# A change to a kernel

A Trainium2 kernel in raw Bass. Each change is traced through the code before it is run; then its result is given, and at the end why.

## The inputs

From the reference program:

~~~python
kernel_name = 'mk_conv_preact_d2_conv_nchw768_32eb48'
~~~

The reference program's inputs, by name, type and shape:

~~~text
x: float32 [2, 768, 64, 64]
L0_conv_in_proj_w: float32 [1536, 768]
L0_conv_conv_w: float32 [1536, 1, 3, 3]
L0_conv_conv_b: float32 [1536]
L0_conv_x_proj_w: float32 [56, 1536]
L0_conv_dt_w: float32 [1, 1536, 48]
L0_conv_dt_b: float32 [1, 1536]
L0_conv_A_log: float32 [1, 1536, 4]
L0_conv_D_param: float32 [1, 1536]
L0_conv_ln_g: float32 [1536]
L0_conv_ln_b: float32 [1536]
L0_conv_out_proj_w: float32 [768, 1536]
L1_conv_W_qkv: float32 [768, 768]
L1_conv_W_out: float32 [768, 768]
L1_conv_temp: float32 [12, 1]
~~~

## The kernel

This version passes the check below. Parts that the changes do not touch are left out, as marked.

~~~python
from contextlib import ExitStack
import concourse.bass as bass
# ... lines 3 to 8 stand in the diff
EXPSET = "natural_log_exp_and_others"
def wait(eng, sem, value):
    if value > 0:
        eng.wait_ge(sem, value)
def group_norm_scale(vec, pe, act, nc, s, stats, nstat, tmp, psum, quad, eps, scale, bias):
    own, dev, mean_g, var_g = tmp[:, 0:2], tmp[:, 2:3], tmp[:, 3:4], tmp[:, 4:5]
    lg, half = tmp[:, 5:6], tmp[:, 6:7]
    v, p, a = s
    def vector_steps(v0, p0, a0):
        nc.vector.bn_aggr(own, stats.rearrange("p n s -> p (n s)")).then_inc(v, 1)
        vec.wait_ge(p, p0 + 1)
        nc.vector.tensor_copy(mean_g, psum[:, 0:1]).then_inc(v, 1)
        vec.wait_ge(v, v0 + 2)
        nc.vector.tensor_sub(dev, own[:, 0:1], mean_g).then_inc(v, 1)
        vec.wait_ge(v, v0 + 3)
        nc.vector.tensor_mul(dev, dev, dev).then_inc(v, 1)
# ... lines 25 to 27 left out
        nc.vector.tensor_scalar(var_g, psum[:, 1:2], eps, None, ALU.add).then_inc(v, 1)
        vec.wait_ge(a, a0 + 2)
        nc.vector.tensor_mul(lg, half, half).then_inc(v, 1)
        vec.wait_ge(v, v0 + 7)
        nc.vector.tensor_mul(lg, lg, var_g).then_inc(v, 1)
        vec.wait_ge(v, v0 + 8)
        nc.vector.tensor_scalar(lg, lg, -0.5, 1.5, ALU.mult, ALU.add).then_inc(v, 1)
        vec.wait_ge(v, v0 + 9)
        nc.vector.tensor_mul(scale, lg, half).then_inc(v, 1)
        vec.wait_ge(v, v0 + 10)
        nc.vector.tensor_scalar(bias, mean_g, scale, -1.0, ALU.mult, ALU.mult).then_inc(v, 1)
    def tensor_steps(v0, p0, a0):
        pe.wait_ge(v, v0 + 1)
        nc.tensor.matmul(psum[:, 0:1], quad, own[:, 0:1], start=True, stop=True).then_inc(p, 1)
        pe.wait_ge(v, v0 + 5)
        nc.tensor.matmul(psum[:, 1:2], quad, dev, start=True, stop=True).then_inc(p, 1)
    def scalar_steps(v0, p0, a0):
        act.wait_ge(v, v0 + 6)
        nc.scalar.activation(lg, var_g, ACT.Ln).then_inc(a, 1)
        act.wait_ge(a, a0 + 1)
        nc.scalar.activation(half, lg, ACT.Exp, scale=-0.5).then_inc(a, 1)
    return vector_steps, tensor_steps, scalar_steps
GN_V, GN_P, GN_A = 11, 2, 2
def build(nc, x, win, wout, xpw, dtw, cw, cols, alog, wqkv, wo2, temp, quad_d, pick_d, sel_d, selb_d,
          ident_d, out):
    B, C, H, W = x.shape
    T = H * W
    ROWS = 8
    N = ROWS * W
    CPB = H // ROWS
    NCH = B * CPB
    XT = C // P
    K = win.shape[0]
    NT = NCH * K
    R = dtw.shape[0]
    NS = 4
    PW = W + 2
    XTR = x.rearrange("b (p t) h w -> b p t (h w)", t=XT)
    OUTR = out.rearrange("b (p t) h w -> b p t (h w)", t=XT)
# ... lines 67 to 72 stand in the diff
        quad = sbk("quad", [P, P])
        gsc = sbk("gsc", [P, 2 * B])
        gbi = sbk("gbi", [P, 2 * B])
# ... lines 76 to 82 stand in the diff
        layer0(nc, shared)
        layer1(nc, shared)
def layer0(nc, g):
    (B, C, T, N, ROWS, W, CPB, NCH, XT, K, NT, R, NS, PW) = (
        g[n] for n in "B C T N ROWS W CPB NCH XT K NT R NS PW".split())
    XTR, x1_d, woc_d, bc_d = g["XTR"], g["x1_d"], g["woc_d"], g["bc_d"]
    quad, gsc, gbi, stats1, gtmp = g["quad"], g["gsc"], g["gbi"], g["stats1"], g["gtmp"]
    DI = K * P
    with ExitStack() as ctx:
        def sb(name, shape):
            return ctx.enter_context(nc.sbuf_tensor(name, shape, F32))
        cwt = sb("conv_w", [P, K, 9])
        colt = sb("cols", [P, 5, K])
        At = sb("A", [P, K * NS])
        xpt = sb("xproj_w", [P, K, R + 2 * NS])
        dtt = sb("dt_w", [64 + R, DI // 2])
# ... lines 99 to 102 left out
        with ExitStack() as c0:
            NXR = 4
            xs = c0.enter_context(nc.sbuf_tensor("xstage", [P, NXR, T], F32))
            stats0 = c0.enter_context(nc.sbuf_tensor("stats0", [P, B, CPB * XT, 6], F32))
            wst = c0.enter_context(nc.sbuf_tensor("wstage", [P, K, C], F32))
            wsg = c0.enter_context(nc.sbuf_tensor("wscaled", [P, K, C], F32))
            avg = c0.enter_context(nc.sbuf_tensor("avg", [P, P], F32))
            pm = c0.enter_context(nc.psum_tensor("pm", [P, 2, 512], F32))
            pb = c0.enter_context(nc.psum_tensor("pb", [P, 512], F32))
            pg = c0.enter_context(nc.psum_tensor("pg", [P, 512], F32))
            s_par = c0.enter_context(nc.semaphore("s_par"))
            s_wst = c0.enter_context(nc.semaphore("s_wst"))
            s_xs = [c0.enter_context(nc.semaphore(f"s_xs{n}")) for n in range(NXR)]
            s_st = c0.enter_context(nc.semaphore("s_st"))
            s_gv = c0.enter_context(nc.semaphore("s_gv"))
            s_gp = c0.enter_context(nc.semaphore("s_gp"))
            s_ga = c0.enter_context(nc.semaphore("s_ga"))
            s_set = c0.enter_context(nc.semaphore("s_set"))
            s_wsg = c0.enter_context(nc.semaphore("s_wsg"))
            s_cm = c0.enter_context(nc.semaphore("s_colmean"))
            s_bmp = c0.enter_context(nc.semaphore("s_bmp"))
            s_cen = c0.enter_context(nc.semaphore("s_cen"))
            s_wod = c0.enter_context(nc.semaphore("s_wod"))
            s_A = c0.enter_context(nc.semaphore("s_A"))
            H2 = C // 2
            params = [(cwt[:], g["cw"]), (colt[:], g["cols"]), (At[:], g["alog"]), (xpt[:], g["xpw"]),
                      (dtt[0:R, :], g["dtw"][:, 0:DI // 2]), (dtt[64:64 + R, :], g["dtw"][:, DI // 2:DI]),
                      (quad[:], g["quad_d"]), (pick[:], g["pick_d"])]
            NB = T // 512
            with nc.Block() as block:
                @block.sync
                def _(sp):
                    for dst, src in params:
                        sp.dma_start(dst, src).then_inc(s_par, 16)
                    for n in range(B * XT):
                        b, t = divmod(n, XT)
                        wait(sp, s_st, NB * (n - NXR + 1))
                        sp.dma_start(xs[:, n % NXR, :], XTR[b, :, t, :]).then_inc(s_xs[n % NXR], 16)
# ... lines 141 to 143 left out
                    for m in range(XT):
                        sp.dma_start(woc_d[m], wsg[:, :, m * P:(m + 1) * P]).then_inc(s_wod, 16)
                    sp.wait_ge(s_wod, 16 * XT)
                def steps(b):
                    return group_norm_scale(nc.vector, nc.tensor, nc.scalar, nc, (s_gv, s_gp, s_ga),
                                            stats0[:, b], NB * XT, gtmp, pg, quad[:], 1e-5,
                                            gsc[:, b:b + 1], gbi[:, b:b + 1])
                @block.vector
                def _(vec):
                    nc.vector.memset(avg[:], 1.0 / DI).then_inc(s_set, 1)
                    nc.vector.memset(ones32[:], 1.0).then_inc(s_set, 1)
                    for n in range(B * XT):
                        b, t = divmod(n, XT)
# ... lines 157 to 160 left out
                    vec.wait_ge(s_par, 16 * len(params))
                    vec.wait_ge(s_st, NB * B * XT)
                    for b in range(B):
                        v0, p0, a0 = b * GN_V, b * GN_P, b * GN_A
                        wait(vec, s_gv, v0)
                        steps(b)[0](v0, p0, a0)
# ... lines 167 to 173 left out
                    nc.vector.tensor_copy(bm[:], pb[:, 0:XT]).then_inc(s_set, 1)
                @block.scalar
                def _(act):
                    nc.scalar.preload_act_table_set(EXPSET)
                    act.wait_ge(s_par, 16 * len(params))
# ... lines 179 to 182 left out
                    for k in range(K):
                        nc.scalar.activation(wsg[:, k, :], wst[:, k, :], ACT.Copy,
                                             scale=lng[:, k:k + 1]).then_inc(s_wsg, 1)
# ... lines 186 to 188 left out
                def _(pe):
                    pe.wait_ge(s_set, 1)
                    pe.wait_ge(s_wsg, K)
                    for h in range(2):
                        for k in range(K):
                            last = nc.tensor.matmul(pm[:, h, 0:H2], avg[:], wsg[:, k, h * H2:(h + 1) * H2],
                                                    start=(k == 0), stop=(k == K - 1))
                        last.then_inc(s_cm, 1)
                    for m in range(XT):
                        for k in range(K):
                            last = nc.tensor.matmul(pb[:, m:m + 1], wst[:, k, m * P:(m + 1) * P],
                                                    lnb[:, k:k + 1], start=(k == 0), stop=(k == K - 1))
                    last.then_inc(s_bmp, 1)
                    for b in range(B):
                        steps(b)[1](b * GN_V, b * GN_P, b * GN_A)
        NW, NO, NV, NX, NG = 2, 2, 3, 2, 3
        NU = 3 * K + 4
        HALF = K // 2
        WR = sb("win_ring", [P, NW, XT, P])
        OR = sb("wout_ring", [P, NO, HALF, P])
# ... lines 209 to 213 left out
        XN = sb("xn", [P, XT, N + W])
# ... lines 215 to 229 left out
        def ps(name, shape):
            return ctx.enter_context(nc.psum_tensor(name, shape, F32))
# ... lines 232 to 235 left out
        def sem(name):
            return ctx.enter_context(nc.semaphore(name))
        s_win = [sem(f"s_win{n}") for n in range(NW)]
        s_wor = [sem(f"s_wor{n}") for n in range(NO)]
        s_xin, s_bw, s_b, s_c = sem("s_xin"), sem("s_bw"), [sem("s_b0"), sem("s_b1")], sem("s_c")
        s_xrl = [sem(f"s_xrl{n}") for n in range(NX)]
        s_xrs = [sem(f"s_xrs{n}") for n in range(NX)]
        (s_xn, s_inp, s_row, s_rowev, s_vev, s_hin, s_hout, s_tap0, s_tap, s_silu, s_xp, s_xd, s_dt,
# ... lines 244 to 246 left out
         s_zero, s_wp, s_wm, s_oa) = (sem("q_" + n) for n in (
# ... lines 248 to 280 left out
        def cols_of(c):
            k = c % CPB
            lo = 0 if k == 0 else (ROWS * k + 1) * W
            hi = T if k == CPB - 1 else (ROWS * (k + 1) + 1) * W
# ... lines 285 to 292 left out
        def load_x(eng, c):
            lo, hi = cols_of(c)
            wait(eng, s_inp, K * c)
            eng.dma_start(XN[:, :, 0:hi - lo], XTR[c // CPB, :, :, lo:hi]).then_inc(s_xin, 16)
        with nc.Block() as block:
# ... lines 298 to 354 left out
            def _(pe):
                def in_proj(i):
                    c, j = divmod(i, K)
                    lo, hi = cols_of(c)
# ... lines 359 to 363 left out
                    if c % CPB == 0:
                        off = W
                        for t in range(XT):
                            last = nc.tensor.matmul(p_in[:, 0:W], WR[:, i % NW, t, :], XN[:, t, 0:W],
# ... lines 368 to 371 left out
                    for t in range(XT):
                        last = nc.tensor.matmul(p_in[:, 0:n], WR[:, i % NW, t, :], XN[:, t, off:off + n],
                                                start=(t == 0), stop=(t == XT - 1))
                    last.then_inc(s_inp, 1)
                for S in range(SLOTS):
# ... lines 377 to 385 left out
                    if c is not None:
# ... lines 387 to 391 left out
                        for k in range(h * HALF, (h + 1) * HALF):
                            last = nc.tensor.matmul(p_op[:], OR[:, e % NO, k - h * HALF, :], ucol(c * K + k),
# ... lines 394 to 411 left out
                    for q in range(3):
# ... lines 413 to 417 left out
                        for k in range(4 * q, 4 * q + 4):
                            last = nc.tensor.matmul(p_ms[0:R + 2 * NS, :], xpt[:, k, :], ucol(c * K + k),
# ... lines 420 to 433 left out
            def _(act):
                nc.scalar.preload_act_table_set(EXPSET)
                act.wait_ge(s_pad, 1)
                def load_norm(c):
                    lo, hi = cols_of(c)
# ... lines 439 to 443 left out
                def decay(i, n):
# ... lines 445 to 447 left out
                    nc.scalar.activation(decays[e % NDA], RR[:, i % 2, :], ACT.Exp,
                                         scale=At[:, j * NS + n:j * NS + n + 1]).then_inc(s_da, 1)
# ... lines 450 to 468 left out
                for S in range(SLOTS):
# ... lines 470 to 513 left out
                    if c is not None:
                        act.wait_ge(s_mean, c + 1)
                        nc.scalar.activation(MS[:], p_ms[:], ACT.Square).then_inc(s_msq, 1)
# ... lines 517 to 521 left out
                    if i is not None:
# ... lines 523 to 528 left out
                        nc.scalar.activation(rows(p_cv[:]), win_view(i, 1, 1), ACT.Identity,
                                             bias=convb[:, j:j + 1], scale=cwt[:, j, 4:5]).then_inc(s_tap0, 1)
                    c = chunk_at(S, S_LN + 1)
                    if c is not None:
# ... lines 533 to 536 left out
                        nc.scalar.activation(RS[:], RS[:], ACT.Exp, scale=-0.5).then_inc(s_rs0, 1)
                    c = chunk_at(S, S_LN - 1)
                    if c is not None:
                        act.wait_ge(s_ln, K * (c + 1))
                        nc.scalar.activation(LS[:], p_ln[:], ACT.Copy).then_inc(s_ls, 1)
# ... lines 542 to 544 left out
            def _(pool):
# ... lines 546 to 548 left out
                for S in range(SLOTS):
                    i = tile(S, L_Y)
                    if i is not None:
                        gi = G[:, i % NG]
                        pool.wait_ge(s_cm, i + 1)
                        nc.gpsimd.tensor_tensor(gi[:, 0:2], gi[:, 0:2], gi[:, 2:4], ALU.add).then_inc(s_ns1, 1)
                    i = tile(S, L_CH)
                    if i is not None:
# ... lines 557 to 559 left out
                        nc.gpsimd.tensor_tensor(TM[:], EE[:], TM[:], ALU.subtract).then_inc(s_w1, 1)
                        nc.gpsimd.tensor_tensor(RR[:, h, :], RR[:, h, :], LL[:], ALU.add).then_inc(s_w3, 1)
                        pool.wait_ge(s_w1, i + 1)
                        pool.wait_ge(s_w3, i + 1)
                        nc.gpsimd.tensor_tensor(RR[:, h, :], RR[:, h, :], TM[:], ALU.add).then_inc(s_delta, 1)
                        pool.wait_ge(s_delta, i + 1)
                        wait(pool, s_dbu, i)
                        nc.gpsimd.tensor_tensor(DU[:], RR[:, h, :], ucol(i), ALU.mult).then_inc(s_du, 1)
# ... lines 568 to 570 left out
                        nc.gpsimd.tensor_tensor(G[:, i % NG], DU[:].unsqueeze(1).broadcast_to([P, NS, N]),
                                                BB[:, c % 2], ALU.mult).then_inc(s_dbu, 1)
# ... lines 573 to 579 left out
                    if c is not None:
                        pool.wait_ge(s_var, c + 1)
                        nc.gpsimd.tensor_scalar(MS[:], MS[:], 0.0, 1e-5, ALU.max, ALU.add).then_inc(s_vare, 1)
                        pool.wait_ge(s_rs0, c + 1)
                        for q, (o, a, b2) in enumerate(((LS, RS, RS), (LS, LS, MS), (LS, None, None), (RS, RS, LS))):
# ... lines 585 to 588 left out
                            else:
                                op = nc.gpsimd.tensor_tensor(o[:], a[:], b2[:], ALU.mult)
                            op.then_inc(s_nt if q < 3 else s_rstd, 1)
            @block.vector
            def _(vec):
                def scan(i, n):
                    c, j = divmod(i, K)
# ... lines 596 to 603 left out
                    nc.vector.tensor_tensor_scan(gn, decays[e % NDA], gn, init, ALU.mult, ALU.add)\
# ... lines 605 to 608 left out
                def times_c(i):
# ... lines 610 to 612 left out
                    nc.vector.tensor_tensor(gi, gi, CB[:], ALU.mult).then_inc(s_cm, 1)
                def tap(i, q):
                    dy, dx = TAPS[q]
                    c, j = divmod(i, K)
# ... lines 617 to 621 left out
                    if q == len(TAPS) - 1:
                        dst = ucol(i)
                        if i >= NU:
                            cf, jf = divmod(i - NU, K)
                            vec.wait_ge(s_op, 2 * XT * cf + 2 * XT - (1 if jf < HALF else 0))
                    nc.vector.scalar_tensor_tensor(rows(dst), win_view(i, dy, dx),
                                                   cwt[:, j, 3 * dy + dx:3 * dy + dx + 1],
                                                   rows(p_cv[:]), ALU.mult, ALU.add).then_inc(s_tap, 1)
                def skip_add(i):
                    vec.wait_ge(s_ns1, i + 1)
                    vec.wait_ge(s_du, i + 1)
                    nc.vector.scalar_tensor_tensor(ucol(i), ucol(i), Dp[:, i % K:i % K + 1], G[:, i % NG, 0, :],
                                                   ALU.mult, ALU.add).then_inc(s_ns2, 1)
                def last_add(i):
                    vec.wait_ge(s_ns2, i + 1)
                    nc.vector.tensor_tensor(ucol(i), ucol(i), G[:, i % NG, 1, :], ALU.add).then_inc(s_y, 1)
                def scale_out(r):
                    vec.wait_ge(s_op, 2 * r + 2)
                    vec.wait_ge(s_rstd, r // XT + 1)
                    nc.vector.tensor_tensor(p_op[:], p_op[:], RS[:], ALU.mult).then_inc(s_oa, 1)
                def residual_add(r):
# ... lines 643 to 645 left out
                    nc.vector.scalar_tensor_tensor(XR[:, r % NX, :], p_op[:], bm[:, m:m + 1], XR[:, r % NX, :],
                                                   ALU.add, ALU.add).then_inc(s_ov, 1)
                for S in range(SLOTS):
                    a, b, y, r = tile(S, L_SCAN), tile(S, L_CONV), tile(S, L_Y), out_at(S, S_OV)
                    c = chunk_at(S, S_LN + 1)
                    if c is not None:
                        vec.wait_ge(s_e2, c + 1)
                        nc.vector.tensor_tensor(MS[:], p_ms[:], MS[:], ALU.subtract).then_inc(s_var, 1)
# ... lines 654 to 663 left out
                        keep_state(a)
                    if b is not None:
                        tap(b, 4)
                    if b is not None:
                        for n in range(5, len(TAPS)):
                            tap(b, n)
                    if a is not None:
                        times_c(a)
                    if y is not None:
                        skip_add(y)
                        last_add(y)
                    r = out_at(S, S_OV + 1)
                    if r is not None:
                        c, m = divmod(r, XT)
                        bb, k = divmod(c, CPB)
                        vec.wait_ge(s_ov, r + 1)
# ... lines 680 to 700 stand in the diff
        small = sb("small", [P, 8, XT])
        tmpc = sb("tmpc", [P, XT])
        sel = sb("sel", [P, XT, NH])
        lsel = sb("lsel", [P, XT, NH])
        selb = sb("selb", [NH, C])
        ident = sb("ident", [P, P])
# ... lines 707 to 875 stand in the diff
                    nc.vector.tensor_scalar(small[:, 0, :], small[:, 0, :], 1e-24, None, ALU.max).then_inc(s_n2, 1)
                    vec.wait_ge(s_n2, 4 * b + 2)
                    nc.vector.reciprocal(small[:, 1, :], small[:, 0, :]).then_inc(s_n2, 1)
                    vec.wait_ge(s_n2, 4 * b + 3)
                    nc.vector.tensor_mul(small[:, 6, :], small[:, 1, :], tmpc[:]).then_inc(s_n2, 1)
                    vec.wait_ge(s_n2, 4 * b + 4)
# ... lines 882 to 921 stand in the diff
                    nc.vector.tensor_mul(small[:, 2, :], small[:, 2, :], small[:, 4, :]).then_inc(s_fin, 1)
                    vec.wait_ge(s_fin, f0 + 4)
                    nc.vector.tensor_scalar(small[:, 3, :], small[:, 2, :], -1.0, -1.0, ALU.mult, ALU.add)\
# ... lines 925 to 939 stand in the diff
    from concourse.bass_utils import run_bass_kernel_spmd
    a = {n.replace("L0_conv_", "").replace("L1_conv_", "l1_"): np.asarray(v) for n, v in inputs.items()}
    C, DI = 768, 1536
    XT, K = C // P, DI // P
    NH = a["l1_temp"].shape[0]
    def col(v):
        return v.reshape(K, P).T
    head = np.arange(C) // (C // NH)
    pick = np.zeros((P, 2, P), np.float32)
    pick[:64, 0] = pick[64:, 1] = 1.0 / (32 * DI)
    arrays = {
        "x": a["x"],
        "win": a["in_proj_w"].reshape(K, P, P, XT).transpose(0, 2, 3, 1),
        "wout": a["out_proj_w"].T.reshape(K, P, P, XT).transpose(1, 0, 3, 2).reshape(P, K, C),
        "xpw": a["x_proj_w"].T.reshape(K, P, -1).transpose(1, 0, 2),
        "dtw": a["dt_w"][0].T,
        "cw": a["conv_w"].reshape(K, P, 9).transpose(1, 0, 2),
        "cols": np.stack([col(a["conv_b"]), col(a["dt_b"][0]), col(a["D_param"][0]), col(a["ln_g"]),
                          col(a["ln_b"])], axis=1),
        "alog": a["A_log"][0].reshape(K, P, -1).transpose(1, 0, 2).reshape(P, -1),
        "wqkv": a["l1_W_qkv"].T.reshape(P, XT, C),
        "wo2": a["l1_W_out"].T.reshape(XT, P, P, XT).transpose(1, 0, 3, 2).reshape(P, XT, C),
        "temp": a["l1_temp"][head, 0].reshape(XT, P).T,
        "quad_d": np.kron(np.eye(P // 4), np.full((4, 4), 0.25)).astype(np.float32),
        "pick_d": pick,
        "sel_d": (head.reshape(XT, P).T[:, :, None] == np.arange(NH)).astype(np.float32),
        "selb_d": (np.arange(NH)[:, None] == head).astype(np.float32),
        "ident_d": np.eye(P, dtype=np.float32),
# ... lines 968 to 970 left out
    args = [nc.dram_tensor(n, v.shape, mybir.dt.from_np(v.dtype), kind="ExternalInput").ap()
            for n, v in arrays.items()]
    out = nc.dram_tensor("out", a["x"].shape, F32, kind="ExternalOutput").ap()
# ... lines 974 to 976 left out
~~~

## The check

Each version is built for the chip and then run in the instruction-level simulator with its race detector on. The run must end, and the outputs must be finite and agree with the reference within bounds. A version can fail by a data race, a semaphore race, a deadlock, NaN or inf, wrong values, a read of memory that it has not written, or a refusal by the build. The simulator fills memory that was never written with NaN and refuses most reads of bytes that still belong to an earlier tile. The race detector takes semaphore waits and drains, with what follows from them, as order. Queue order serves between TensorE's matmuls and transposes, except in the row-tile case below; on another engine it does not order a compute instruction's write after an earlier compute instruction's read, whatever the distance. It also counts as data races, when nothing orders them, two engines on one PSUM bank and 32-partition quadrant, reads included; two matmuls from different row tiles of one tiling mode into one bank and quadrant; and two Pool instructions in which different Q7 cores both read or both write the same 16 partitions, the cores being counted from each operand's start partition. A wait on an engine's compute instruction covers its earlier compute instructions. Most reads of SBUF or PSUM bytes last written under another tensor's name are refused, padding included.

## Change 1, to the kernel above

~~~diff
--- before.py
+++ after.py
@@ -3,6 +3,7 @@
 from concourse import mybir
 from concourse.alu_op_type import AluOpType as ALU
 F32 = mybir.dt.float32
+F32R = mybir.dt.float32r
 ACT = mybir.ActivationFunctionType
 AX = mybir.AxisListType
 P = 128
@@ -67,6 +68,7 @@
     x1_d = nc.dram_tensor("x1_scratch", [B, P, XT, T], F32).ap()
     woc_d = nc.dram_tensor("wout_scratch", [XT, P, K, P], F32).ap()
     bc_d = nc.dram_tensor("bc_scratch", [NCH, 2 * NS, N], F32).ap()
+    ws_d = nc.dram_tensor("wsplit_scratch", [2, XT, P, 2, C], F32).ap()
     with ExitStack() as keep:
         def sbk(name, shape):
             return keep.enter_context(nc.sbuf_tensor(name, shape, F32))
@@ -76,7 +78,7 @@
         stats1 = sbk("stats1", [P, B, CPB * XT, 6])
         gtmp = sbk("gtmp", [P, 8])
         shared = dict(B=B, C=C, T=T, N=N, ROWS=ROWS, W=W, CPB=CPB, NCH=NCH, XT=XT, K=K, NT=NT, R=R, NS=NS, PW=PW,
-                      XTR=XTR, OUTR=OUTR, x1_d=x1_d, woc_d=woc_d, bc_d=bc_d, quad=quad, gsc=gsc, gbi=gbi,
+                      XTR=XTR, OUTR=OUTR, x1_d=x1_d, woc_d=woc_d, bc_d=bc_d, ws_d=ws_d, quad=quad, gsc=gsc, gbi=gbi,
                       stats1=stats1, gtmp=gtmp, win=win, wout=wout, xpw=xpw, dtw=dtw, cw=cw, cols=cols,
                       alog=alog, wqkv=wqkv, wo2=wo2, temp=temp, quad_d=quad_d, pick_d=pick_d, sel_d=sel_d,
                       selb_d=selb_d, ident_d=ident_d)
@@ -680,21 +682,20 @@
                         nc.vector.bn_stats(stats1[:, bb, m * CPB + k, :], XR[:, r % NX, :]).then_inc(s_bn, 1)
 def layer1(nc, g):
     (B, C, T, N, CPB, XT) = (g[n] for n in "B C T N CPB XT".split())
-    x1_d, OUTR = g["x1_d"], g["OUTR"]
+    x1_d, ws_d, OUTR = g["x1_d"], g["ws_d"], g["OUTR"]
     quad, gsc, gbi, stats1, gtmp = g["quad"], g["gsc"], g["gbi"], g["stats1"], g["gtmp"]
     NH = 12
     TB = N // P
+    NR = 4
     with ExitStack() as ctx:
-        def sb(name, shape):
-            return ctx.enter_context(nc.sbuf_tensor(name, shape, F32))
-        def ps(name, shape):
-            return ctx.enter_context(nc.psum_tensor(name, shape, F32))
-        WQ = sb("wqkv", [P, XT, C])
-        WO = sb("wo", [P, XT, C])
-        WA = sb("wo_attn", [P, XT, C])
+        def sb(name, shape, dtype=F32):
+            return ctx.enter_context(nc.sbuf_tensor(name, shape, dtype))
+        WX = sb("w_split", [P, XT, 2, C], F32R)
+        WS = sb("wo_split", [P, 2, C], F32R)
+        WR = sb("wo_raw", [P, C])
+        XH = sb("x_split", [P, NR, 2, N], F32R)
         XC = sb("xc", [P, 2, XT, N])
         WW = sb("w_all", [P, XT, T])
-        W2 = sb("w_sq", [P, XT, N])
         JK = sb("junk", [P, 2, N])
         n2 = sb("n2", [P, XT, CPB])
         dn = sb("dn", [P, XT, CPB])
@@ -707,169 +708,263 @@
         mx = sb("mx", [P, 4, TB])
         lz = sb("lz", [P, TB, NH])
         pi = sb("pi", [P, TB, NH])
-        PT = sb("pi_t", [NH, N])
+        PT = sb("pi_t", [NH, 2, N])
         sh = sb("sh", [NH, CPB + 1])
-        p_w = ps("p_w", [P, 2, N])
-        p_lg = ps("p_lg", [P, N])
-        p_pt = ps("p_pt", [P, N])
-        p_pb = ps("p_pb", [P, 2, N])
-        p_sm = ps("p_sm", [P, N])
+        banks = ctx.enter_context(nc.psum_tensor("banks", [P, 8, N], F32))
+        p_w, p_pb = banks[:, 0:XT, :], banks[:, 0:2, :]
+        p_lg, p_pt = banks[:, 6, :], banks[:, 7, :]
+        p_sm, p_sh = banks[:, 7, :], banks[:, 6, :]
         def sem(name):
             return ctx.enter_context(nc.semaphore(name))
         s_par, s_gv, s_gp, s_ga = sem("t_par"), sem("t_gv"), sem("t_gp"), sem("t_ga")
         s_xl = [sem("t_xl0"), sem("t_xl1")]
         s_os = [sem("t_os0"), sem("t_os1")]
-        (s_xn, s_qk, s_cp, s_ss, s_n2, s_lsel, s_w2, s_lg, s_mx, s_lz, s_ez, s_pi, s_tp, s_pt, s_pb, s_q,
-         s_dn, s_sp, s_fin, s_wa, s_o, s_oe, s_sh) = (sem("t_" + n) for n in (
-             "xn qk cp ss n2 lsel w2 lg mx lz ez pi tp pt pb q dn sp fin wa o oe sh").split())
-        params = [(WQ[:], g["wqkv"]), (WO[:], g["wo2"]), (tmpc[:], g["temp"]), (sel[:], g["sel_d"]),
-                  (selb[:], g["selb_d"]), (ident[:], g["ident_d"])]
+        s_wx = [sem(f"t_wx{q}") for q in range(XT)]
+        (s_wq, s_wh, s_wl, s_wor, s_oh, s_ol, s_wos, s_wqs, s_hi, s_lo, s_mm, s_acc, s_ev,
+         s_xn, s_ss, s_n2, s_lsel, s_w2, s_lg, s_mx, s_lz, s_ez, s_pi, s_tp, s_pt, s_pb, s_q,
+         s_dn, s_sp, s_fin, s_sh) = (sem("t_" + n) for n in (
+             "wq wh wl wor oh ol wos wqs hi lo mm acc ev "
+             "xn ss n2 lsel w2 lg mx lz ez pi tp pt pb q dn sp fin sh").split())
+        params = [(tmpc[:], g["temp"]), (sel[:], g["sel_d"]), (selb[:], g["selb_d"]), (ident[:], g["ident_d"])]
         NP_ = 16 * len(params)
         NM, NF = 3, 6
         def steps(b):
             return group_norm_scale(nc.vector, nc.tensor, nc.scalar, nc, (s_gv, s_gp, s_ga),
                                     stats1[:, b], CPB * XT, gtmp, p_sm, quad[:], 1e-5,
                                     gsc[:, B + b:B + b + 1], gbi[:, B + b:B + b + 1])
+        def wait_used(eng, h):
+            if h >= 0:
+                u, q = divmod(h, XT)
+                if q == XT - 1:
+                    eng.wait_ge(s_acc, XT * (u + 1))
+                else:
+                    eng.wait_ge(s_mm, (XT - 1) * u + q + 1)
+        def hi(h):
+            return XH[:, h % NR, 0, :]
+        def lo(h):
+            return XH[:, h % NR, 1, :]
+        def f32(ap):
+            return ap.bitcast(F32)
         with nc.Block() as block:
-            def store(sp, b, k):
-                cc = b * CPB + k
-                sp.wait_ge(s_oe, XT * (cc + 1))
-                sp.dma_start(OUTR[b, :, :, k * N:(k + 1) * N], XC[:, k % 2]).then_inc(s_os[k % 2], 16)
             @block.sync
             def _(sp):
+                def store(b, k):
+                    u = (2 * b + 1) * CPB + k
+                    sp.wait_ge(s_ev, XT * (u + 1))
+                    sp.dma_start(OUTR[b, :, :, k * N:(k + 1) * N], XC[:, k % 2]).then_inc(s_os[k % 2], 16)
+                def load_weights(b, ph):
+                    for q in range(XT):
+                        wait_used(sp, XT * ((2 * b + ph) * CPB - 1) + q)
+                        sp.dma_start(f32(WX[:, q]), ws_d[ph, q]).then_inc(s_wx[q], 16)
+                sp.dma_start(WW[:, :, 0:C], g["wqkv"]).then_inc(s_wq, 16)
                 for dst, src in params:
                     sp.dma_start(dst, src).then_inc(s_par, 16)
                 for b in range(B):
-                    for ph in range(2):
-                        for k in range(CPB):
-                            u = (2 * b + ph) * CPB + k
-                            cc = b * CPB + k
-                            if k >= 2:
-                                if ph == 0:
-                                    sp.wait_ge(s_qk, XT * (cc - 1))
-                                else:
-                                    sp.wait_ge(s_os[u % 2], 16 * ((b * CPB + k - 2) // 2 + 1))
-                            elif ph == 1:
-                                sp.wait_ge(s_qk, XT * (b * CPB + CPB))
-                            elif b > 0:
-                                sp.wait_ge(s_os[u % 2], 16 * (b * CPB // 2))
-                            sp.dma_start(XC[:, u % 2], x1_d[b, :, :, k * N:(k + 1) * N]).then_inc(s_xl[u % 2], 16)
-                            if ph == 1 and k >= 1:
-                                store(sp, b, k - 1)
-                    store(sp, b, CPB - 1)
+                    for k in range(CPB):
+                        u = 2 * b * CPB + k
+                        if k >= 2:
+                            sp.wait_ge(s_lo, XT * (u - 1))
+                        elif b:
+                            sp.wait_ge(s_os[k], 16 * (b * CPB // 2))
+                        sp.dma_start(XC[:, u % 2], x1_d[b, :, :, k * N:(k + 1) * N]).then_inc(s_xl[u % 2], 16)
+                        if b == 0:
+                            q = k - 1
+                            if k == 1:
+                                sp.wait_ge(s_wh, XT)
+                                sp.wait_ge(s_wl, XT)
+                                for q2 in range(XT):
+                                    sp.dma_start(ws_d[0, q2], f32(WX[:, q2])).then_inc(s_wqs, 16)
+                            if 0 <= q < XT:
+                                wait(sp, s_oh, q)
+                                wait(sp, s_ol, q)
+                                sp.dma_start(WR[:], g["wo2"][:, q, :]).then_inc(s_wor, 16)
+                            if 0 < q <= XT:
+                                sp.wait_ge(s_oh, q)
+                                sp.wait_ge(s_ol, q)
+                                sp.dma_start(ws_d[1, q - 1], f32(WS[:])).then_inc(s_wos, 16)
+                    if b == 0:
+                        sp.wait_ge(s_wqs, 16 * XT)
+                        sp.wait_ge(s_wos, 16 * XT)
+                    load_weights(b, 1)
+                    for k in range(CPB):
+                        u = (2 * b + 1) * CPB + k
+                        if k < 2:
+                            sp.wait_ge(s_dn, XT * (b * CPB + CPB - 1 + k))
+                        else:
+                            sp.wait_ge(s_os[u % 2], 16 * ((b * CPB + k - 2) // 2 + 1))
+                        sp.dma_start(XC[:, u % 2], x1_d[b, :, :, k * N:(k + 1) * N]).then_inc(s_xl[u % 2], 16)
+                        if k >= 1:
+                            store(b, k - 1)
+                    if b < B - 1:
+                        load_weights(b + 1, 0)
+                    store(b, CPB - 1)
                 for n in range(2):
                     sp.wait_ge(s_os[n], 16 * (B * CPB // 2))
             @block.tensor
             def _(pe):
+                def product(b, ph, k):
+                    u = (2 * b + ph) * CPB + k
+                    for q in range(XT):
+                        h = XT * u + q
+                        if u == 0:
+                            pe.wait_ge(s_wl, q + 1)
+                        elif k == 0:
+                            pe.wait_ge(s_wx[q], 16 * (2 * b + ph))
+                        pe.wait_ge(s_lo, h + 1)
+                        for m in range(XT):
+                            if q == 0:
+                                wait(pe, s_ev, XT * (u - 1) + m + 1)
+                            cols = slice(m * P, (m + 1) * P)
+                            nc.tensor.matmul(p_w[:, m, :], WX[:, q, 0, cols], hi(h), start=(q == 0), stop=False)
+                            nc.tensor.matmul(p_w[:, m, :], WX[:, q, 0, cols], lo(h), start=False, stop=False)
+                            last = nc.tensor.matmul(p_w[:, m, :], WX[:, q, 1, cols], hi(h),
+                                                    start=False, stop=(q == XT - 1))
+                            if q == XT - 1:
+                                last.then_inc(s_acc, 1)
+                        if q < XT - 1:
+                            last.then_inc(s_mm, 1)
+                for b in range(B):
+                    steps(b)[1](b * GN_V, b * GN_P, b * GN_A)
                 pe.wait_ge(s_par, NP_)
                 for b in range(B):
-                    steps(b)[1](b * GN_V, b * GN_P, b * GN_A)
-                for b in range(B):
-                    wait(pe, s_oe, XT * CPB * b)
                     for k in range(CPB):
-                        cc = b * CPB + k
-                        u = 2 * b * CPB + k
-                        pe.wait_ge(s_xn, cc + 1)
-                        for t in range(XT):
-                            n = XT * cc + t
-                            wait(pe, s_cp, n - 1)
-                            for q in range(XT):
-                                last = nc.tensor.matmul(p_w[:, n % 2, :], WQ[:, q, t * P:(t + 1) * P],
-                                                        XC[:, u % 2, q, :], start=(q == 0), stop=(q == XT - 1))
-                            last.then_inc(s_qk, 1)
+                        product(b, 0, k)
                     pe.wait_ge(s_lsel, b + 1)
-                    for k in range(CPB):
-                        cc = b * CPB + k
-                        pe.wait_ge(s_w2, cc + 1)
+                    def logits(cc, blocks):
+                        pe.wait_ge(s_w2, XT * (cc + 1))
                         wait(pe, s_lz, cc)
-                        for tb in range(TB):
+                        for tb in blocks:
                             for t in range(XT):
                                 last = nc.tensor.matmul(p_lg[:, tb * NH:(tb + 1) * NH],
-                                                        W2[:, t, tb * P:(tb + 1) * P], lsel[:, t, :],
+                                                        XC[:, cc % 2, t, tb * P:(tb + 1) * P], lsel[:, t, :],
                                                         start=(t == 0), stop=(t == XT - 1))
-                        last.then_inc(s_lg, 1)
-                        pe.wait_ge(s_pi, cc + 1)
-                        wait(pe, s_pt, cc)
-                        for tb in range(TB):
-                            last = nc.tensor.transpose(p_pt[0:NH, tb * P:(tb + 1) * P], pi[:, tb, :], ident[:])
-                        last.then_inc(s_tp, 1)
+                        if blocks[-1] == TB - 1:
+                            last.then_inc(s_lg, 1)
+                    def broadcast(cc, t):
+                        n = XT * cc + t
                         pe.wait_ge(s_pt, cc + 1)
-                        for t in range(XT):
-                            n = XT * cc + t
-                            wait(pe, s_q, n - 1)
-                            wait(pe, s_dn, n - 1)
-                            nc.tensor.matmul(p_pb[:, n % 2, :], selb[:, t * P:(t + 1) * P], PT[:],
-                                             start=True, stop=True).then_inc(s_pb, 1)
+                        wait(pe, s_q, n - 1)
+                        wait(pe, s_dn, n - 1)
+                        nc.tensor.matmul(p_pb[:, n % 2, :], selb[:, t * P:(t + 1) * P], PT[:, cc % 2, :],
+                                         start=True, stop=True).then_inc(s_pb, 1)
+                    for k in range(-1, CPB):
+                        cc = b * CPB + k
+                        more = k + 1 < CPB
+                        if k >= 0:
+                            for t in range(4):
+                                broadcast(cc, t)
+                        if more:
+                            logits(cc + 1, range(0, TB // 2))
+                        if k >= 0:
+                            broadcast(cc, 4)
+                        if more:
+                            logits(cc + 1, range(TB // 2, TB))
+                        if k >= 0:
+                            broadcast(cc, 5)
+                        if more:
+                            pe.wait_ge(s_pi, cc + 2)
+                            wait(pe, s_pt, cc + 1)
+                            for tb in range(TB):
+                                last = nc.tensor.transpose(p_pt[0:NH, tb * P:(tb + 1) * P], pi[:, tb, :], ident[:])
+                            last.then_inc(s_tp, 1)
                     pe.wait_ge(s_sh, b + 1)
                     for t in range(XT):
-                        last = nc.tensor.matmul(p_sm[:, 8 + t:9 + t], selb[:, t * P:(t + 1) * P],
+                        last = nc.tensor.matmul(p_sh[:, 64 + t:65 + t], selb[:, t * P:(t + 1) * P],
                                                 sh[:, CPB:CPB + 1], start=True, stop=True)
                     last.then_inc(s_sp, 1)
-                    pe.wait_ge(s_wa, XT * (b + 1))
                     for k in range(CPB):
-                        cc = b * CPB + k
-                        for m in range(XT):
-                            n = XT * cc + m
-                            wait(pe, s_oe, n - 1)
-                            for q in range(XT):
-                                last = nc.tensor.matmul(p_w[:, n % 2, :], WA[:, q, m * P:(m + 1) * P],
-                                                        WW[:, q, k * N:(k + 1) * N],
-                                                        start=(q == 0), stop=(q == XT - 1))
-                            last.then_inc(s_o, 1)
+                        product(b, 1, k)
             @block.scalar
             def _(act):
                 nc.scalar.preload_act_table_set(EXPSET)
+                act.wait_ge(s_wq, 16)
+                for q in range(XT):
+                    nc.scalar.activation(WX[:, q, 0, :], WW[:, q, 0:C], ACT.Copy).then_inc(s_wh, 1)
                 for b in range(B):
                     steps(b)[2](b * GN_V, b * GN_P, b * GN_A)
                 for b in range(B):
                     act.wait_ge(s_gv, GN_V * B)
-                    for k in range(CPB + 1):
-                        cc = b * CPB + k
-                        if k < CPB:
-                            u = 2 * b * CPB + k
-                            act.wait_ge(s_xl[u % 2], 16 * (u // 2 + 1))
-                            o = XC[:, u % 2]
-                            nc.scalar.activation(o, o, ACT.Identity, bias=gbi[:, B + b:B + b + 1],
-                                                 scale=gsc[:, B + b:B + b + 1]).then_inc(s_xn, 1)
-                        if k >= 1:
-                            for t in range(XT):
-                                n = XT * (cc - 1) + t
-                                act.wait_ge(s_cp, n + 1)
-                                wait(act, s_ss, n - 1)
-                                nc.scalar.activation(JK[:, n % 2, :], WW[:, t, (k - 1) * N:k * N], ACT.Square,
-                                                     accum_out=n2[:, t, k - 1:k]).then_inc(s_ss, 1)
+                    def squares(k, t):
+                        n = XT * (b * CPB + k) + t
+                        act.wait_ge(s_ev, XT * (2 * b * CPB + k) + t + 1)
+                        wait(act, s_ss, n - 1)
+                        nc.scalar.activation(JK[:, n % 2, :], WW[:, t, k * N:(k + 1) * N], ACT.Square,
+                                             accum_out=n2[:, t, k:k + 1]).then_inc(s_ss, 1)
                     for k in range(CPB):
                         cc = b * CPB + k
-                        wait(act, s_lg, cc)
-                        wait(act, s_dn, XT * cc)
-                        act.wait_ge(s_cp, XT * CPB * (b + 1))
-                        nc.scalar.activation(W2[:], WW[:, :, k * N:(k + 1) * N], ACT.Square).then_inc(s_w2, 1)
+                        u = 2 * b * CPB + k
+                        act.wait_ge(s_xl[u % 2], 16 * (u // 2 + 1))
+                        o = XC[:, u % 2]
+                        nc.scalar.activation(o, o, ACT.Identity, bias=gbi[:, B + b:B + b + 1],
+                                             scale=gsc[:, B + b:B + b + 1]).then_inc(s_xn, 1)
+                        act.wait_ge(s_xn, cc + 1)
+                        for t in range(XT):
+                            wait_used(act, XT * u + t - NR)
+                            nc.scalar.activation(hi(XT * u + t), XC[:, u % 2, t, :], ACT.Copy).then_inc(s_hi, 1)
+                            if k >= 1:
+                                squares(k - 1, t)
+                        if b == 0 and 1 <= k <= XT:
+                            act.wait_ge(s_wor, 16 * k)
+                            wait(act, s_wos, 16 * (k - 1))
+                            nc.scalar.activation(WS[:, 0, :], WR[:], ACT.Copy).then_inc(s_oh, 1)
+                    for t in range(XT):
+                        squares(CPB - 1, t)
+                    act.wait_ge(s_lo, XT * (2 * b + 1) * CPB)
+                    for k in range(CPB):
+                        cc = b * CPB + k
+                        wait(act, s_lg, cc - 1)
+                        for t in range(XT):
+                            if k >= 2:
+                                act.wait_ge(s_dn, XT * (cc - 2) + t + 1)
+                            nc.scalar.activation(XC[:, k % 2, t, :], WW[:, t, k * N:(k + 1) * N], ACT.Square)\
+                              .then_inc(s_w2, 1)
                         act.wait_ge(s_lz, cc + 1)
                         nc.scalar.activation(lz[:], lz[:], ACT.Exp).then_inc(s_ez, 1)
                         act.wait_ge(s_tp, cc + 1)
-                        wait(act, s_pb, XT * cc)
-                        nc.scalar.activation(PT[:], p_pt[0:NH, :], ACT.Copy, accum_out=sh[:, k:k + 1])\
+                        wait(act, s_pb, XT * (cc - 1))
+                        nc.scalar.activation(PT[:, k % 2, :], p_pt[0:NH, :], ACT.Copy, accum_out=sh[:, k:k + 1])\
                           .then_inc(s_pt, 1)
                     act.wait_ge(s_fin, NF * (b + 1))
-                    for q in range(XT):
-                        wait(act, s_o, XT * CPB * b)
-                        nc.scalar.activation(WA[:, q, :], WO[:, q, :], ACT.Copy, scale=small[:, 5, q:q + 1])\
-                          .then_inc(s_wa, 1)
+                    for k in range(CPB):
+                        u = (2 * b + 1) * CPB + k
+                        for t in range(XT):
+                            wait_used(act, XT * u + t - NR)
+                            nc.scalar.activation(hi(XT * u + t), WW[:, t, k * N:(k + 1) * N], ACT.Copy,
+                                                 scale=small[:, 5, t:t + 1]).then_inc(s_hi, 1)
             @block.vector
             def _(vec):
+                vec.wait_ge(s_wq, 16)
+                for q in range(XT):
+                    vec.wait_ge(s_wh, q + 1)
+                    nc.vector.tensor_sub(WX[:, q, 1, :], WW[:, q, 0:C], f32(WX[:, q, 0, :])).then_inc(s_wl, 1)
                 for b in range(B):
                     wait(vec, s_gv, GN_V * b)
                     steps(b)[0](b * GN_V, b * GN_P, b * GN_A)
                 vec.wait_ge(s_par, NP_)
                 for b in range(B):
+                    def keep_w(k, t):
+                        n = XT * (2 * b * CPB + k) + t
+                        vec.wait_ge(s_acc, n + 1)
+                        if n == 0:
+                            vec.wait_ge(s_wl, XT)
+                        nc.vector.tensor_copy(WW[:, t, k * N:(k + 1) * N], p_w[:, t, :]).then_inc(s_ev, 1)
+                    def rest_of_x(k, t):
+                        h = XT * (2 * b * CPB + k) + t
+                        vec.wait_ge(s_hi, h + 1)
+                        nc.vector.tensor_sub(lo(h), XC[:, k % 2, t, :], f32(hi(h))).then_inc(s_lo, 1)
                     for k in range(CPB):
-                        cc = b * CPB + k
-                        for t in range(XT):
-                            n = XT * cc + t
-                            vec.wait_ge(s_qk, n + 1)
-                            if b:
-                                vec.wait_ge(s_o, XT * CPB * b)
-                            nc.vector.tensor_copy(WW[:, t, k * N:(k + 1) * N], p_w[:, n % 2, :]).then_inc(s_cp, 1)
+                        for t in range(NR - 1):
+                            rest_of_x(k, t)
+                        if k:
+                            for t in range(XT):
+                                keep_w(k - 1, t)
+                        for t in range(NR - 1, XT):
+                            rest_of_x(k, t)
+                        if b == 0 and 1 <= k <= XT:
+                            vec.wait_ge(s_oh, k)
+                            nc.vector.tensor_sub(WS[:, 1, :], WR[:], f32(WS[:, 0, :])).then_inc(s_ol, 1)
+                    for t in range(XT):
+                        keep_w(CPB - 1, t)
                     vec.wait_ge(s_ss, XT * CPB * (b + 1))
                     nc.vector.reduce_sum(small[:, 0, :], n2[:], AX.X).then_inc(s_n2, 1)
                     vec.wait_ge(s_n2, 4 * b + 1)
@@ -882,40 +977,51 @@
                     wait(vec, s_lg, CPB * b)
                     nc.vector.tensor_tensor(lsel[:], sel[:], small[:, 6, :].unsqueeze(2).broadcast_to([P, XT, NH]),
                                             ALU.mult).then_inc(s_lsel, 1)
-                    for k in range(CPB):
-                        cc = b * CPB + k
-                        m0 = NM * cc
-                        lg = p_lg[:, 0:TB * NH].rearrange("p (t h) -> p t h", h=NH)
+                    lg = p_lg[:, 0:TB * NH].rearrange("p (t h) -> p t h", h=NH)
+                    def less_max(cc):
                         vec.wait_ge(s_lg, cc + 1)
                         nc.vector.tensor_reduce(mx[:, 0, :], lg, AX.X, ALU.max).then_inc(s_mx, 1)
-                        vec.wait_ge(s_mx, m0 + 1)
+                        vec.wait_ge(s_mx, NM * cc + 1)
                         wait(vec, s_pi, cc)
                         nc.vector.tensor_tensor(lz[:], lg, mx[:, 0, :].unsqueeze(2).broadcast_to([P, TB, NH]),
                                                 ALU.subtract).then_inc(s_lz, 1)
+                    def over_sum(cc):
                         vec.wait_ge(s_ez, cc + 1)
                         nc.vector.reduce_sum(mx[:, 1, :], lz[:], AX.X).then_inc(s_mx, 1)
-                        vec.wait_ge(s_mx, m0 + 2)
+                        vec.wait_ge(s_mx, NM * cc + 2)
                         nc.vector.reciprocal(mx[:, 2, :], mx[:, 1, :]).then_inc(s_mx, 1)
-                        vec.wait_ge(s_mx, m0 + 3)
+                        vec.wait_ge(s_mx, NM * cc + 3)
                         wait(vec, s_tp, cc)
                         nc.vector.tensor_tensor(pi[:], lz[:], mx[:, 2, :].unsqueeze(2).broadcast_to([P, TB, NH]),
                                                 ALU.mult).then_inc(s_pi, 1)
-                        for t in range(XT):
-                            n = XT * cc + t
-                            vec.wait_ge(s_pb, n + 1)
-                            wait(vec, s_dn, n - 1)
-                            nc.vector.tensor_tensor_reduce(out=JK[:, n % 2, :], in0=W2[:, t, :], in1=p_pb[:, n % 2, :],
-                                                           scale=1.0, scalar=0.0, op0=ALU.mult, op1=ALU.add,
-                                                           accum_out=dn[:, t, k:k + 1]).then_inc(s_dn, 1)
-                            o = WW[:, t, k * N:(k + 1) * N]
-                            nc.vector.tensor_tensor(o, o, p_pb[:, n % 2, :], ALU.mult).then_inc(s_q, 1)
+                    def weigh(cc, t):
+                        n, k = XT * cc + t, cc % CPB
+                        vec.wait_ge(s_pb, n + 1)
+                        wait(vec, s_dn, n - 1)
+                        nc.vector.tensor_tensor_reduce(out=JK[:, n % 2, :], in0=XC[:, k % 2, t, :],
+                                                       in1=p_pb[:, n % 2, :], scale=1.0, scalar=0.0, op0=ALU.mult,
+                                                       op1=ALU.add, accum_out=dn[:, t, k:k + 1]).then_inc(s_dn, 1)
+                        o = WW[:, t, k * N:(k + 1) * N]
+                        nc.vector.tensor_tensor(o, o, p_pb[:, n % 2, :], ALU.mult).then_inc(s_q, 1)
+                    for k in range(-1, CPB):
+                        cc = b * CPB + k
+                        if k >= 0:
+                            for t in range(XT - 1):
+                                weigh(cc, t)
+                        if k + 1 < CPB:
+                            less_max(cc + 1)
+                        if k >= 0:
+                            weigh(cc, XT - 1)
+                        if k + 1 < CPB:
+                            over_sum(cc + 1)
                     vec.wait_ge(s_pt, CPB * (b + 1))
                     nc.vector.reduce_sum(sh[:, CPB:CPB + 1], sh[:, 0:CPB], AX.X).then_inc(s_sh, 1)
                     f0 = NF * b
                     vec.wait_ge(s_dn, XT * CPB * (b + 1))
                     nc.vector.reduce_sum(small[:, 2, :], dn[:], AX.X).then_inc(s_fin, 1)
                     vec.wait_ge(s_sp, b + 1)
-                    nc.vector.tensor_scalar(small[:, 3, :], p_sm[:, 8:8 + XT], 1e-8, None, ALU.add).then_inc(s_fin, 1)
+                    nc.vector.tensor_scalar(small[:, 3, :], p_sh[:, 64:64 + XT], 1e-8, None, ALU.add)\
+                      .then_inc(s_fin, 1)
                     vec.wait_ge(s_fin, f0 + 2)
                     nc.vector.reciprocal(small[:, 4, :], small[:, 3, :]).then_inc(s_fin, 1)
                     vec.wait_ge(s_fin, f0 + 3)
@@ -925,15 +1031,29 @@
                       .then_inc(s_fin, 1)
                     vec.wait_ge(s_fin, f0 + 5)
                     nc.vector.reciprocal(small[:, 5, :], small[:, 3, :]).then_inc(s_fin, 1)
-                    for k in range(CPB):
-                        cc = b * CPB + k
+                    vec.wait_ge(s_fin, f0 + 6)
+                    vec.wait_ge(s_q, XT * CPB * (b + 1))
+                    def rest_of_q(k, t):
+                        h = XT * ((2 * b + 1) * CPB + k) + t
+                        vec.wait_ge(s_hi, h + 1)
+                        nc.vector.scalar_tensor_tensor(lo(h), WW[:, t, k * N:(k + 1) * N], small[:, 5, t:t + 1],
+                                                       f32(hi(h)), ALU.mult, ALU.subtract).then_inc(s_lo, 1)
+                    def add_out(k, m):
                         u = (2 * b + 1) * CPB + k
                         vec.wait_ge(s_xl[u % 2], 16 * (u // 2 + 1))
-                        for m in range(XT):
-                            n = XT * cc + m
-                            vec.wait_ge(s_o, n + 1)
-                            o = XC[:, u % 2, m, :]
-                            nc.vector.tensor_tensor(o, o, p_w[:, n % 2, :], ALU.add).then_inc(s_oe, 1)
+                        vec.wait_ge(s_acc, XT * u + m + 1)
+                        o = XC[:, u % 2, m, :]
+                        nc.vector.tensor_tensor(o, o, p_w[:, m, :], ALU.add).then_inc(s_ev, 1)
+                    for k in range(CPB):
+                        for t in range(NR - 1):
+                            rest_of_q(k, t)
+                        if k:
+                            for m in range(XT):
+                                add_out(k - 1, m)
+                        for t in range(NR - 1, XT):
+                            rest_of_q(k, t)
+                    for m in range(XT):
+                        add_out(CPB - 1, m)
 def kernel(**inputs):
     import numpy as np
     import concourse.bacc as bacc
~~~

### Trace

1. Hunks, in order.
 - Adds `F32R`.
 - Adds DRAM `ws_d` [2, XT, P, 2, C] and passes it in `shared`.
 - Layer 1 buffers: `WQ`, `WO`, `WA`, `W2` go; `WX`, `WS`, `WR`, `XH` (4 slots) come; `PT` gets two slots.
 - One PSUM tensor `banks` [P, 8, N] is cut into `p_w` (0-5), `p_pb` (0-1), `p_lg`/`p_sh` (6), `p_pt`/`p_sm` (7).
 - Semaphores: `s_wq, s_wh, s_wl, s_wor, s_oh, s_ol, s_wos, s_wqs, s_wx[q], s_hi, s_lo, s_mm, s_acc, s_ev` new; `s_qk, s_cp, s_wa, s_o, s_oe` gone.
 - Sync, tensor, scalar and vector streams of layer 1 are rewritten around hi/lo splits.

2. Shapes. XT = 768/128 = 6. `stats0` has CPB * XT rows while `NB * XT` are filled, so T/512 = H/8, giving W = 64 and N = 512. TB = 4. The storing schedule for `WS` runs through q = 6, so CPB is at least 7; with a square image CPB = 8 and T = 4096.

3. Space. Per partition: WX 36864, WS 6144, WR 3072, XH 16384, XC 24576, WW 98304, JK 4096, PT 4096, selb 3072 and about 2.2 KB of small ones make about 199 KB in decimal bytes. The kept tensors add about 3 KB for B = 2. The usable size is about 208 KiB = 212992 bytes by the Trainium skill's SBUF page, so more than 5 KiB remains. PSUM is 8 x 2 KiB = 16 KiB exactly, and layer 0's tensors are closed by then.

4. Operands. Does a DMA cast into float32r? `sp.dma_start(f32(WX[:, q]), ws_d[ph, q])` views both sides as float32, so it does not. The matmuls pair F32R with F32R, and `hi`/`lo` are written by ScalarE and VectorE into F32R tensors. Each output is 512 columns in one bank. Nothing here is seen to be refused.

5. Accumulation. In `product`, `start=(q == 0)` stands only on the first of the three matmuls for each m, and bank m holds only that group. Six groups are open at once, but in six banks, so no `first_mm` clears another group's bits.

6. Start of the weights. Sync loads `WW[:, :, 0:C]` (s_wq 16). ScalarE waits 16 and writes `WX[:, q, 0]` (s_wh to 6). VectorE waits `s_wh, q + 1` and writes `WX[:, q, 1]` (s_wl to 6). Sync at k = 1 waits both 6 before storing to `ws_d[0]`. These run without a cycle. Does `keep_w(0, 0)` overwrite `WW` under a reader? It waits `s_wl, XT`, which follows every `s_wh`, so no.

7. `WS`/`WR` ring. At k = 2 sync waits `s_oh 1`, `s_ol 1`, refills `WR` (s_wor 32), then stores `WS` (s_wos 16). ScalarE at k = 2 waits `s_wor 32` and `s_wos 16` before writing `WS[:, 0]`, and VectorE waits `s_oh 2` before `WS[:, 1]`. One transfer per semaphore is in flight, so the counts name one DMA each. Ordered.

8. Reloads of `WX`. `load_weights(0, 1)` calls `wait_used` with 42 + q, i.e. u = 7: s_mm 36..40 for q = 0..4, s_acc 48 for q = 5. PE waits `s_wx[q], 16` at u = 8. Both directions are closed, and `ws_d` is read only after `s_wqs 96` and `s_wos 96`.

9. Group norm. PE runs both `steps(b)[1]` before `s_par`; `quad` was loaded in layer 0, so the removed order does not matter. `s_gv`, `s_gp`, `s_ga` advance as before, in bank 7, which nothing else touches then. VectorE and ScalarE pass it.

10. First trip, u = 0. ScalarE: `s_xn` 1, then hi(0)..hi(3) unheld (`wait_used` of -4..-1). VectorE runs `rest_of_x(0, 0..2)`, `k` is 0 so no `keep_w`, then `rest_of_x(0, 3..5)`. hi(4) needs s_mm 1, hi(5) needs s_mm 2; PE gives them after s_lo 1 and 2. s_hi and s_lo reach 6, PE finishes u = 0, s_mm = 5, s_acc = 6. No cycle.

11. Second trip, u = 1, ScalarE. The loop is
 `wait_used(act, XT * u + t - NR)`, `activation(hi(XT * u + t), ...)`, then inside the same t loop `if k >= 1: squares(k - 1, t)`.
 At t = 0: hi(6) needs s_mm 3, which is met; s_hi becomes 7. Next `squares(0, 0)` does `act.wait_ge(s_ev, XT * (2 * b * CPB + k) + t + 1)` with k = 0, t = 0, so s_ev >= 1.

12. Who raises s_ev to 1? Only `keep_w` and `add_out` increment it. In VectorE's k = 1 trip the order is `for t in range(NR - 1): rest_of_x(k, t)`, i.e. t = 0, 1, 2, and only then `keep_w(0, 0..5)`. `rest_of_x(1, 0)` has h = 6 and waits s_hi >= 7, met. `rest_of_x(1, 1)` has h = 7 and waits s_hi >= 8.

13. Can s_hi reach 8 first? hi(7) is ScalarE's t = 1 activation, placed behind `squares(0, 0)` in the same stream. That stream is held at s_ev >= 1. No other instruction increments s_hi or s_ev in this phase. So ScalarE holds at s_ev = 0 for `keep_w(0, 0)`, and VectorE holds at s_hi = 7 for hi(7). The Trainium skill's PSUM page states these queues are strict FIFO, so neither later instruction can overtake the held wait.

14. Is there a rescue from skew elsewhere? VectorE's k = 0 trip contains no `keep_w`, as `if k:` is false, so s_ev is 0 whatever the timing. PE has s_acc = 6 and waits s_lo >= 8 at q = 1 of u = 1. Sync stops soon too: at k = 3 it waits s_lo >= 12. Nothing outside the pair helps, on any schedule.

15. Remaining places, briefly. In phase 1 the scalar loop has hi alone, with no `squares`, so that shape does not recur. `logits(cc + 1)` in bank 6 comes after `wait(pe, s_lz, cc)`, which follows both VectorE reads of `p_lg`. The `p_sh` columns 64-69 are written after `s_sh`, when the last logits have been read.

16. Forecast. Nothing found before u = 1 is a race, an unwritten read or a refusal. The cycle between `squares(0, 0)` and `rest_of_x(1, 1)` is met on every schedule at the second chunk, so the run is expected to hang there. A builder objection to the float32r views is the main alternative, and no printed line supports it.

Verdict before the run: it deadlocks (chance of passing: 3 in 100).

### Result

The version deadlocked.

~~~text
DeadlockException: Deadlock detected!
simulate(): machine quiescent with 48 timeline(s) still parked — deadlock:
  core 0 I-27459: parked on SemWait { wait: SyncWait { sync_type: semaphore, id: 197, ant_name: Some("t_oh"), wait_mode: sem_ge_imm, wait_value: Some(1), wait_reg: None }, receive_overhead_ns: 0 }
  core 0 I-27754: parked on SemWait { wait: SyncWait { sync_type: semaphore, id: 205, ant_name: Some("t_ev"), wait_mode: sem_ge_imm, wait_value: Some(1), wait_reg: None }, receive_overhead_ns: 29 }
~~~

## Trying a fix

Steps 11 to 13 found it. `t_ev` at 1 is ScalarE's `squares(0, 0)` wait, and equally PE's at `u = 1`; two of 48 parked timelines are printed. `t_oh` at 1 is sync's `k = 2` wait. ScalarE must issue the hi parts VectorE needs before `squares`.

~~~diff
--- before.py
+++ after.py
@@ -902,5 +902,6 @@
                             wait_used(act, XT * u + t - NR)
                             nc.scalar.activation(hi(XT * u + t), XC[:, u % 2, t, :], ACT.Copy).then_inc(s_hi, 1)
-                            if k >= 1:
+                        if k >= 1:
+                            for t in range(XT):
                                 squares(k - 1, t)
                         if b == 0 and 1 <= k <= XT:
~~~

VectorE now gets hi parts 0 to 2 before any `squares`, reaches `keep_w` and raises `s_ev` by six; PE then frees the slots for hi parts 4 and 5. No count or byte changes, and `n2` is summed only after `s_ss`. The `WS` ring, the softmax overlap and the second phase show no cycle when followed. The remaining risk is a hidden race or a precision miss in code that the hang kept from running. Chance of passing: 83 in 100.

The patched version passed the check.

The run confirms the order: with all six hi parts issued ahead of `squares`, the held waits are gone and the program passes; it was not run on a chip. The patch cures the fault. It gives up the interleaving of hi parts and squares: the squares of chunk k - 1 now stand behind hi part 5 of chunk k, and so behind all six `keep_w` of chunk k - 1. No other place needs mending.

## Why change 1 failed

In an in-order queue, whatever a partner needs before it can answer must stand ahead of the wait for that answer. The order is read from the code; that ScalarE and VectorE queues are strict FIFO is the PSUM page's statement. By it a chip would hang too (not run).

Before the change VectorE's copies waited on `s_qk` alone in the first batch, and PE raised it from `s_xn`, which ScalarE issued ahead of its squares.

The trace in hindsight. The verdict was right, and steps 11 to 13 decided it.

Step 14 has two false places.
- "waits s_lo >= 8 at q = 1 of u = 1": PE stops earlier, at q = 0, where `wait(pe, s_ev, XT * (u - 1) + m + 1)` needs 1 for m = 0.
- "at k = 3 it waits s_lo >= 12": sync stops at k = 2, in `wait(sp, s_oh, q)` with q = 1.

Neither alters the cycle.

Step 2 gives too low a bound: q is k - 1, so the last store of `WS`, at q = 6, falls in k = 7 and needs CPB of at least 8, not 7. The value 8 that the trace goes on to use meets this. The builder raised no objection to the float32r views, in the failing version or in the patched version, which settles step 16's doubt.

To carry over. When one engine's loop interleaves producing a ring with consuming another engine's results, write both engines' orders side by side from the first trip where both kinds of work occur, and check that every item the partner needs before each reply is issued ahead of the wait for that reply.
